# A change to a kernel

A Trainium2 kernel in raw Bass. Each change is traced through the code before it is run; then its result is given, and at the end why.

## The inputs

From the reference program:

~~~python
kernel_name = 'mk_gnn_preln_d4_gnn_r16_3c1c4b'
~~~

The reference program's inputs, by name, type and shape:

~~~text
x: float32 [3125, 128]
src: int32 [100000]
dst: int32 [100000]
edge_type_16: int32 [100000]
edge_weight: float32 [100000]
L0_gnn_W1: float32 [128, 128]
L0_gnn_a_src1: float32 [4, 32]
L0_gnn_a_dst1: float32 [4, 32]
L0_gnn_b1: float32 [128]
L0_gnn_W2: float32 [128, 128]
L0_gnn_a_src2: float32 [4, 32]
L0_gnn_a_dst2: float32 [4, 32]
L0_gnn_b2: float32 [128]
L1_gnn_weights: float32 [4, 128, 128]
L2_gnn_Wself1: float32 [128, 128]
L2_gnn_Wneigh1: float32 [128, 128]
L2_gnn_b1: float32 [128]
L2_gnn_Wself2: float32 [128, 128]
L2_gnn_Wneigh2: float32 [128, 128]
L2_gnn_b2: float32 [128]
L2_gnn_Wself3: float32 [128, 128]
L2_gnn_Wneigh3: float32 [128, 128]
L2_gnn_b3: float32 [128]
L2_gnn_Wskip1: float32 [128, 128]
L2_gnn_Wskip2: float32 [128, 128]
L2_gnn_g1: float32 [128]
L2_gnn_beta1: float32 [128]
L2_gnn_g2: float32 [128]
L2_gnn_beta2: float32 [128]
L2_gnn_g3: float32 [128]
L2_gnn_beta3: float32 [128]
L2_gnn_a1: float32 []
L2_gnn_a2: float32 []
L2_gnn_a3: float32 []
L3_gnn_edge_emb_W: float32 [16, 32]
L3_gnn_msg_W: float32 [128, 160]
L3_gnn_msg_b: float32 [128]
L3_gnn_upd_W: float32 [128, 128]
L3_gnn_upd_b: float32 [128]
L3_gnn_ln_g: float32 [128]
L3_gnn_ln_b: float32 [128]
~~~

## The kernel

This version passes the check below. Parts that the changes do not touch are left out, as marked.

~~~python
from contextlib import ExitStack
import concourse.bass as bass
from concourse import mybir
F32 = mybir.dt.float32
BF16 = mybir.dt.bfloat16
I32 = mybir.dt.int32
ALU = mybir.AluOpType
ACT = mybir.ActivationFunctionType
AX = mybir.AxisListType
N = 3125
D = 128
E = 100000
# ... lines 13 to 19 left out
TP = 128
# ... lines 21 to 23 left out
NP = CH * CW
# ... lines 25 to 31 left out
EC = 784
EL = E - (TP - 1) * EC
GB, GM, GS = 14, 2, 8
JUNK = GB * TP
NCH = 808
TURNS = NCH // (4 * GM)
# ... lines 38 to 42 left out
assert TW * TN == NP and NCH % (4 * GM) == 0 and NCH >= EC + NT - 1
assert TS * NT == N and 0 < XL <= TL <= TP and 0 < EL <= EC and EC % (2 * GB) == 0 and EC % (4 * GM) == 0 and NT == 1 + 3 * 7 + 3
# ... lines 45 to 58 left out
def sweep(eng, n, body):
# ... lines 60 to 62 left out
    with eng.Fori(0, 7) as i:
        for u in range(3):
            slot, turn = at(1 + u)
            body(i * 3 + (1 + u), slot, i + turn)
# ... lines 67 to 79 left out
def turns(eng, first, last, per, body, order=None, ordered=0, after=None):
    start = order.n if order else 0
    with eng.Fori(first, last) as i:
        if order:
            order.off = (i - first) * ordered
        for u in range(per):
            body(i * per + u, u, False)
        if after:
            after(i - first)
    if order:
        assert order.n == start + ordered
        order.n, order.off = start + ordered * (last - first), 0
def steps(eng, g, body, order=None, ordered=0):
    for i in range(2):
        body(i, i, True)
    turns(eng, 1, EC // g // 2, 2, body, order, 2 * ordered)
# ... lines 96 to 104 left out
def group(i, g):
    return slice(g * i, g * i + g) if isinstance(i, int) else bass.ds(i * g, g)
class EdgeSteps:
    def __init__(self, g, areas, dt, upto, ones, loaded, rows, eq_done, summed, targets, copied, added, border_added, carried):
        self.g, self.upto, self.ones = g, upto, ones
        self.loaded, self.rows, self.eq_done, self.summed = loaded, rows, eq_done, summed
        self.targets, self.copied, self.added, self.border_added, self.carried = targets, copied, added, border_added, carried
        half, row, d = g // 2, (g + 1) * TP, g * TP
        n = half * row
        self.per = g + 4
        self.words = (n + 2 * d) // 2
        self.start = [b * row if b < half else (g - 1 - b) * row + (b + 1) * TP for b in range(g)]
        self.diagonal_slot = [b if b < half else half + g - 1 - b for b in range(g)]
        self.flat, self.diagonal, self.eqd, self.border_eq = [], [], [], []
        for a in areas:
            self.border_eq.append(a[:, self.words:self.words + d // 2].bitcast(dt).rearrange("p (b n) -> p b n", b=g))
            a = a[:, 0:self.words].bitcast(dt)
            self.flat.append(a[:, 0:n])
            self.diagonal.append([a[:, 0:n].rearrange("p (i n) -> p i n", n=row)[:, :, 0:TP],
                                  a[:, d:d + half * d].rearrange("p (i n) -> p i n", n=d)[:, :, 0:TP]])
            self.eqd.append(a[:, n + d:n + 2 * d].rearrange("p (b n) -> p b n", b=g))
    def columns(self, s, b, first, last):
        return self.flat[s][:, self.start[b] + (first - b) * TP:self.start[b] + (last - b) * TP]
def graph_layers(nc, x, src, dst, etype, eweight, W1, as1, ad1, b1, W2, as2, ad2, b2, LW,
                 Wself1, Wneigh1, sb1, Wself2, Wneigh2, sb2, Wself3, Wneigh3, sb3, Wskip1, Wskip2,
                 g1, beta1, g2, beta2, g3, beta3, a1, a2, a3, embW, msgW, msgb, updW, updb, lng, lnb,
                 out):
    with ExitStack() as ctx:
        def sb(name, shape, dt=F32):
            return ctx.enter_context(nc.sbuf_tensor(name, shape, dt))
        sems = {}
        def S(name):
            if name not in sems:
                sems[name] = ctx.enter_context(nc.semaphore(name))
            return sems[name]
        edge_d = nc.dram_tensor("edge_weight_and_count", [NP * NP + JUNK, 2], F32).ap()
        edge_m = edge_d[0:NP * NP, :].rearrange("(n d) k -> n (d k)", d=NP)
        count_m = nc.dram_tensor("edge_count", [NP, NP], F32).ap()
        weight_m = nc.dram_tensor("edge_weight_turned", [NP, NP], F32).ap()
        table_d = nc.dram_tensor("message_table", [NP, D], F32).ap()
        types_d = nc.dram_tensor("sorted_types", [NCH, TP], BF16).ap()
        rows_d = nc.dram_tensor("logit_rows", [3 * HEADS, NT * TP], F32).ap()
        parts_d = nc.dram_tensor("logit_row_parts", [3, 2 * NT * TP], BF16).ap()
        rec_d = nc.dram_tensor("sorted_edges", [TP * NCH, 2], I32).ap()
        fm = sb("feature_major", [128, 9 * NP])
        def arr(k):
            return fm[:, k * NP:(k + 1) * NP]
        X, Dinv, H, Sf, Df, P0, P1, P2, P3 = (arr(k) for k in range(9))
        seg = fm[0:TP, 5 * NP:9 * NP].rearrange("p (h n) -> p h n", h=HEADS)
        tiles = sb("tiles", [128, 10176])
        A = [tiles[0:TP, s * NP:(s + 1) * NP] for s in range(3)]
        pair = [tiles[:, u * 3200:u * 3200 + 2 * (HALF[u].stop - HALF[u].start)].rearrange("p (n k) -> p n k", k=2)
                for u in range(2)]
        mask = [tiles[:, 6400 + u * 1600:6400 + u * 1600 + HALF[u].stop - HALF[u].start] for u in range(2)]
# ... lines 159 to 164 stand in the diff
            if name not in mats:
                k = len(mats)
                assert k < 22
                mats[name] = consts[:, k * 128:(k + 1) * 128]
            return mats[name]
        cols = sb("columns", [128, 64])
        col_at = {}
        def col(name):
            if name not in col_at:
                col_at[name] = len(col_at)
                assert len(col_at) <= 64
            return cols[:, col_at[name]:col_at[name] + 1]
        s8 = sb("s8", [TP, NT * HEADS])
        s2 = sb("s2", [TP, NT * HEADS])
        s1 = sb("s1", [TP, NT * HEADS])
        d1 = sb("d1", [TP, HEADS * NT])
        logit = [sb(f"logit_columns{k}", [TP, HEADS * NT]) for k in range(3)]
        selectors = sb("attention_columns", [128, 2 * HEADS])
        smax = sb("smax", [TP, NT, HEADS])
        ident, mean_m, ones_m, block_m = mat("ident"), mat("mean"), mat("ones"), mat("block")
        zeros = sb("zeros", [TP, 512])[:, :]
        junk_i = sb("junk_i", [TP, GB], I32)
        junk_f = sb("junk_f", [TP, GB])
        U = [tiles[:, s * NP:(s + 1) * NP].rearrange("p (h n) -> p h n", h=HEADS) for s in range(3)]
        hp = [tiles[:, 3 * NP + s * 256:3 * NP + (s + 1) * 256].rearrange("p (g n) -> p g n", g=2) for s in range(3)]
        den = sb("attention_sum", [128, AW])
        def accs(q):
            a = P2[:, 2 * AW:4 * AW] if q < 2 else fm[:, 3 * NP:3 * NP + 2 * AW]
            return a.rearrange("p (g n) -> p g n", g=2)
        rows = fm[0:TP, 3 * NP:7 * NP].rearrange("p (s k h n) -> p s k h n", s=2, k=2, h=HEADS)
        parts = [rows[0:3, s, 1, 0, :].bitcast(BF16).rearrange("p (h n) -> p h n", h=2) for s in range(2)]
        turned_rows = den[0:HEADS * NT, 0:3 * TP].rearrange("p (k n) -> p k n", k=3)
        row_rest = den[0:2 * NT, 3 * TP:4 * TP]
        row_parts = den[0:2 * NT, 4 * TP:4 * TP + 3 * TP // 2].bitcast(BF16).rearrange("p (k n) -> p k n", k=3)
        def by_head(a):
            return a.rearrange("p (h t) -> p h t", h=HEADS)
        ecp = EC + 2 * GB
        e0 = 8 * NP - 3 * ecp - 3 * ecp // 2
        keyF, junkD, wF = (fm[0:TP, e0 + k * ecp:e0 + (k + 1) * ecp] for k in range(3))
        e1 = e0 + 3 * ecp
        w3 = fm[0:TP, e1:e1 + 3 * ecp // 2].bitcast(BF16).rearrange("p (c k) -> p c k", k=3)
        upto = sb("upto", [TP, TP])
        upto_b = sb("upto_b", [TP, TP], BF16)
        ones_b = sb("ones_b", [TP, TP], BF16)
        build_s = EdgeSteps(GB, [fm[0:TP, 3 * NP:e0], tiles[0:TP, :]], BF16, upto_b,
                            ones_b[:, 0:1], "edge_keys", "edge_rows", "edge_eq", "edge_summed", "edge_targets",
                            "edge_sums", "counts_added", "border_added", "edge_carry")
        ks = sb("key_slot", [TP, 2, GB])
        ws = sb("value_slot", [TP, 2, GB, 6], BF16)
        vs = sb("sum_slot", [TP, 2, GB, 6])
        border_key = sb("border_key", [TP, 2])
        border_ahead = sb("border_ahead", [TP, 2])
        border_last = sb("border_last", [TP, 1])
        border_sum = sb("border_sum", [TP, 2])
        carry = sb("carry", [TP, 2, 2, 3], BF16)
        pay = sb("weight_and_count", [TP, 2, GB, 2])
        jk = sb("junk_step", [TP, 2, GB])
        idx = sb("target", [TP, 2, GB], I32)
        same = sb("same_key", [TP, 2, GB])
        gs = sb("gather_index", [TP, GS, GM], I32)
        wrec = sb("copies_then_records", [TP, 2 * NCH])
        rec = wrec[:, :].bitcast(I32).rearrange("p (c k) -> p c k", k=2)
        B = [wrec[:, s * AW:(s + 1) * AW] for s in range(2)]
# ... lines 228 to 235 stand in the diff
        lane_row = sb("lane_row", [TP, TP])
        bucket, mark, count, place = (fm[0:TP, 8 * NP + k * EC:8 * NP + (k + 1) * EC] for k in range(4))
        lane = edges[:, :, :].rearrange("p k c -> p (k c)")[:, 0:NCH].bitcast(F32)
        types = edges[:, :, :].rearrange("p k c -> p (k c)")[:, NCH:2 * NCH].bitcast(F32)
        msg_x = fm[0:TW, 5 * NP:5 * NP + TN * D].rearrange("p (t n) -> p t n", t=TN)
        hot = tiles[0:TP, 0:3 * HOT * TP].rearrange("p (s b n) -> p s b n", s=3, b=HOT)
        msg = tiles[0:TP, 2 * TN * D:2 * TN * D + GS * GM * D].rearrange("p (s b n) -> p s b n", s=GS, b=GM)
        type_rows = [tiles[0:TYPE_ROWS, 3072 + s * 512:3584 + s * 512].bitcast(BF16) for s in range(3)]
        type_hot = [tiles[0:TYPE_ROWS, 4608 + s * 512:5120 + s * 512].bitcast(BF16).rearrange("p (b n) -> p b n", b=HOT)
                    for s in range(3)]
        types_turned = tiles[0:TP, 6144:6592].bitcast(BF16).rearrange("p (b n) -> p b n", n=TP)
        assert 2 * TN * D + GS * GM * D <= 3 * NP and GS == 8 and TURNS % 2 and 3 * HOT * TP == 3072 and 6785 <= 2 * TN * D
        LN = [(X, Sf, Df, Df), (X, P2, P3, P3), (X, P2, P3, P3), (P1, P2, P3, P3), (P1, P2, P3, P3),
              (P1, P2, P3, P3), (X, P2, P3, P3), (P1, P2, P3, P3)]
        V = [H, Sf, Df]
        LN_AT = {0: 0, 1: 1, 2: 2, 6: 3, 7: 4}
        NG = 7
        SOURCE = [H, P1, P1, H, Df, Sf]
        alphas = sb("alpha_parts", [128, CH])
        SIN = [H, Df, Sf]
        NM_ATT, NM_MSG = [1, 2], 3
        SEG_ALL = [2 * HEADS * NT * (k + 1) for k in range(2)]
        PS = ctx.enter_context(nc.psum_tensor("PS", [128, CH + 1, 512], F32))
        BIG, SM = PS[:, 0:CH, :], PS[:, CH, :]
        big = BIG[:, :, 0:CW]
        bigT = BIG[:, :, :].rearrange("p b (q n) -> p (b q) n", n=128)
        flat = BIG[:, :, :].rearrange("p b n -> p (b n)")
        half_banks = [range(0, 3), range(3, 7)]
        def cols_of(t):
            return bass.ds(t * TP, TP) if not isinstance(t, int) else slice(t * TP, t * TP + rows_of(t))
        turned_keys = [PS[0:TP, 4 * s:4 * s + 4, :].rearrange("p b (q n) -> p (b q) n", n=TP)[:, 0:GB, :] for s in range(2)]
        counted = [PS[0:TP, 4 * s + 3, 256:256 + GB] for s in range(2)]
        summed = [PS[0:TP, 4 * s + 3, 320:320 + 6 * GB] for s in range(2)]
        assert GB * TP <= 3 * 512 + 256
        acc = [[PS[:, 2 * g + u, 0:AH] for u in range(2)] for g in range(2)]
        kinks = [PS[:, 4 + 2 * h:6 + 2 * h, 0:AH] for h in range(2)]
        def wide(a, q):
            return a[:, q * AW:(q + 1) * AW]
        def two(a):
            return a.rearrange("p (u n) -> p u n", u=2)
        def ch(a):
            return a.rearrange("p (b n) -> p b n", b=CH)
        def chunk(a, b):
            return a[:, b * CW:(b + 1) * CW]
        loads = [("W1", W1), ("W2", W2)] + [(f"LW{k}", LW[k]) for k in range(4)] + [
            ("Wself1", Wself1), ("Wneigh1", Wneigh1), ("Wself2", Wself2), ("Wneigh2", Wneigh2),
            ("Wself3", Wself3), ("Wneigh3", Wneigh3), ("Wskip1", Wskip1), ("Wskip2", Wskip2),
            ("msgx", msgW[:, 0:D]), ("updW", updW)]
        vec = [("as1", as1), ("ad1", ad1), ("b1", b1), ("as2", as2), ("ad2", ad2), ("b2", b2),
               ("sb1", sb1), ("sb2", sb2), ("sb3", sb3), ("g1", g1), ("g2", g2), ("g3", g3),
               ("beta1", beta1), ("beta2", beta2), ("beta3", beta3), ("updb", updb),
               ("lng", lng), ("lnb", lnb)]
        msge = sb("msge", [128, 32])
        msgb_row = sb("msgb_row", [1, D])
# ... lines 290 to 311 left out
        def _(sp):
# ... lines 313 to 321 left out
            sp.dma_start(rec_d.rearrange("(p c) k -> p (c k)", p=TP), Dinv[:, 0:2 * NCH].bitcast(I32)).then_inc(S("records_cleared"), 16)
            def stream(matrix, k):
                def body(t, s, turn):
# ... lines 325 to 353 left out
            def place(q, n):
# ... lines 355 to 372 left out
                sp.wait_ge(S("self_turned"), layer + 1)
                sp.dma_start(rows_d[2 * HEADS:, :].rearrange("h (t p) -> (h t) p", p=TP), turned_rows[:, 2, :]).then_inc(S("self_out"), 16)
                sp.wait_ge(S("rows_out"), 16 * (layer + 1))
                sp.wait_ge(S("parts_out"), 16 * (layer + 1))
                load_rows(0)
            def own_weights(layer):
                sp.wait_ge(S("self_out"), 16 * (layer + 1))
                for h in range(HEADS):
                    sp.dma_start(P3[HC * h:HC * h + HC, :], rows_d[2 * HEADS + h:2 * HEADS + h + 1, 0:NP].to_broadcast([HC, NP])).then_inc(S("self_in"), 16)
            def attention(layer):
                rows_out(layer)
                sp.wait_ge(S("ones_placed"), layer + 1)
                sp.wait_ge(S("nm_ready"), NM_ATT[layer])
                for q in range(AQ):
                    m = AQ * layer + q
                    base = NT * m
                    def body(t, c, k):
                        n = rows_of(t)
                        sp.wait_ge(S("hp_free"), t + (base + 1))
                        features = NM[0:n, t, :] if isinstance(t, int) else NM[:, bass.ds(t, 1), :].rearrange("p o n -> p (o n)")
                        sp.dma_start(hp[c % 3][0:n, :, :].rearrange("p g (e n) -> p g e n", e=2)[:, :, :, 0:HC],
                                     features.rearrange("p (g e n) -> p g e n", g=2, e=2)).then_inc(S(f"features_in{c % 3}"), 16)
                        sp.wait_ge(S("w_made"), t * 2 + (2 * base + 2))
                        sp.dma_start(B[c % 2][0:n, :], count_m[cols_of(t), q * AW:(q + 1) * AW]).then_inc(S(f"block_in{c % 2}"), 16)
                        if isinstance(t, int) and t == 1 and q == 0:
                            load_rows(1)
                            own_weights(layer)
                        if isinstance(t, int) and t == 0 and 0 < q < AQ - 1:
                            sp.wait_ge(S("row_added"), 2 * base)
                            sp.wait_ge(S("kink_made"), 2 * base)
                            sp.wait_ge(S("u_made"), 2 * base)
                            load_rows(q + 1)
                        if isinstance(t, int) and t == 20 and q:
                            place(q - 1, m - 1)
                    sweep6(sp, m, body)
                place(AQ - 1, AQ * layer + AQ - 1)
            sp.wait_ge(S("edges_cleared"), 16 * (2 * NT + 1))
            sp.wait_ge(S("records_cleared"), 16)
            sp.wait_ge(S("count_done"), 1)
            for layer in range(2):
                if layer:
                    sp.wait_ge(S("attended"), 1 * CH)
                stream_pairs(layer, weights_out if layer else counts_out)
                if layer:
                    sp.wait_ge(S("weight_out"), 16 * 3 * NT)
                else:
                    sp.wait_ge(S("count_out"), 16 * 2 * NT)
                sp.wait_ge(S("seg_step"), SEG_ALL[layer])
                attention(layer)
            sp.wait_ge(S("attended"), 2 * CH)
            sp.wait_ge(S("weight_out"), 16 * 3 * NT)
            k = 0
            for j in range(3):
                stream(weight_m, k)
# ... lines 427 to 434 stand in the diff
            sp.wait_ge(S("type_steps"), 3)
            whole = NCH // TP * TP
            sp.dma_start(types_d[0:whole, :].rearrange("(b c) p -> c b p", c=TP),
                         types_turned[:, 0:whole // TP, :]).then_inc(S("types_out"), 16)
            sp.dma_start(types_d[whole:, :], types_turned[0:NCH - whole, whole // TP, :]).then_inc(S("types_out"), 16)
            sp.wait_ge(S("types_out"), 32)
            def load_types(i):
                sp.dma_start(type_rows[i % 3], types_d[i * HOT:(i + 1) * HOT, :].rearrange("c p -> (c p)").unsqueeze(0)
                             .to_broadcast([TYPE_ROWS, HOT * TP])).then_inc(S(f"types_in{i % 3}"), 16)
            for i in range(3):
                load_types(i)
            for b in range(CH):
                sp.wait_ge(S("msg_x_copied"), b + 1)
                sp.dma_start(table_d.rearrange("(p t) n -> p t n", p=TW)[:, 4 * b:4 * b + 4, :],
                             msg_x[:, 4 * b:4 * b + 4, :]).then_inc(S("table_out"), 16)
            for i in range(3, TURNS):
                sp.wait_ge(S("type_steps"), MARKS + i - 2)
                load_types(i)
            for g in range(NG):
                sp.wait_ge(S("out_copied"), g + 1)
                t = tiles_of(g)
                n = TP if t.stop < NT else XL
                sp.dma_start(out[t.start * TP:(t.stop - 1) * TP + n, :].rearrange("(t p) n -> p t n", p=n),
                             NM[0:n, t.start:t.stop, :]).then_inc(S("out_written"), 16)
            sp.wait_ge(S("out_written"), 16 * NG)
        @block.gpsimd
        def _(pool):
            o = Order(pool, S("pool_order"))
            for k, pad in enumerate((NP - 1, NP - 1, 0)):
                o(nc.gpsimd.memset(edges[96:TP, k, EL:], pad))
            o(nc.gpsimd.memset(wF[96:TP, EL:EC], 0.0))
            pool.nop().then_inc(S("fills_made"), 1)
            o(nc.gpsimd.memset(Dinv, 0.0))
            pool.nop().then_inc(S("fills_made"), 1)
            o(nc.gpsimd.memset(ones_m, 1.0))
            o(nc.gpsimd.memset(mean_m, 1.0 / D))
            o(nc.gpsimd.memset(s1[:, :], 0.0))
            o(nc.gpsimd.memset(d1[:, :], 0.0))
            o(nc.gpsimd.memset(smax[:, :, :], 0.0))
            for m in (ident, block_m):
                o(nc.gpsimd.memset(m, 0.0))
            o(nc.gpsimd.memset(X[:, N:NP], 0.0))
            o(nc.gpsimd.memset(ws[:, :, :, :], 1.0))
            o(nc.gpsimd.memset(ws[:, :, :, 4:6], 0.0))
            o(nc.gpsimd.memset(col("eps5"), 1e-5))
            o(nc.gpsimd.memset(col("absent"), ABSENT))
            o(nc.gpsimd.memset(zeros, 0.0))
            o(nc.gpsimd.memset(upto[:, :], 1.0))
            o(nc.gpsimd.affine_select(out=ident, in_=ident, compare_op=ALU.not_equal, fill=1.0,
                                      base=0, pattern=[[-1, 128]], channel_multiplier=1))
            o(nc.gpsimd.affine_select(out=upto[:, :], in_=upto[:, :], compare_op=ALU.is_ge, fill=0.0, base=0,
                                      pattern=[[1, TP]], channel_multiplier=-1))
            o(nc.gpsimd.tensor_copy(upto_b[:, :], upto[:, :]))
            o(nc.gpsimd.memset(ones_b[:, :], 1.0))
            for h in range(HEADS):
                r = slice(HC * h, HC * (h + 1))
                o(nc.gpsimd.memset(block_m[r, r], 1.0))
            o(nc.gpsimd.iota(junk_i[:, 0:GB], pattern=[[TP, GB]], base=NP * NP, channel_multiplier=1))
            pool.nop().then_inc(S("fills_made"), 1)
            pool.wait_ge(S("edges_cleared"), 16 * (2 * NT + 1))
            def scatter(i, s, first):
                pool.wait_ge(S("edge_targets"), i + 1)
                follows = not (first and s == 0)
                if follows:
                    pool.wait_ge(S("counts_added"), i * (16 * GB - 16))
                pool.nop(nofuse=True)
                for a in range(GB):
                    if a == GB - 1 and follows:
                        pool.wait_ge(S("border_added"), i * 16)
                        pool.nop(nofuse=True)
                    nc.gpsimd.indirect_dma_start(
                        out=edge_d, out_offset=bass.IndirectOffsetOnAxis(ap=idx[:, s, a:a + 1], axis=0),
                        in_=pay[:, s, a, :], in_offset=None, bounds_check=NP * NP + JUNK - 1,
                        compute_op=ALU.add).then_inc(S("border_added" if a == GB - 1 else "counts_added"), 16)
            steps(pool, GB, scatter)
            pool.wait_ge(S("counts_added"), 16 * (EC - EC // GB))
            pool.wait_ge(S("border_added"), 16 * (EC // GB))
# ... lines 512 to 529 stand in the diff
                    nc.gpsimd.indirect_dma_start(
                        out=msg[:, s, a, :], out_offset=None, in_=table_d,
                        in_offset=bass.IndirectOffsetOnAxis(ap=gs[:, s, a:a + 1], axis=0)).then_inc(S(f"gathered{s}"), 16)
            for s in range(GS):
                pool.wait_ge(S("gather_index"), s + 1)
                gather(s)
            with pool.Fori(1, TURNS // 2) as i:
                for s in range(GS):
                    pool.wait_ge(S("gather_index"), i * GS + (s + 1))
                    pool.wait_ge(S("messages_summed"), i * GS + (s + 1 - GS))
                    pool.nop(nofuse=True)
                    gather(s)
            for s in range(4):
                pool.wait_ge(S("gather_index"), TURNS // 2 * GS + (s + 1))
                pool.wait_ge(S("messages_summed"), TURNS // 2 * GS + (s + 1 - GS))
                gather(s)
        @block.tensor
        def _(pe):
            pe.nop().then_inc(S("tile_free"), 3)
            pe.nop().then_inc(S("hp_free"), 3)
            def mm(out_ap, lhsT, rhs, start=True, stop=True):
                return nc.tensor.matmul(out_ap, lhsT, rhs, start=start, stop=stop)
            def product(terms, ready, done, by_chunk=None):
                for sem, v in ready:
                    pe.wait_ge(S(sem), v)
                for b in range(CH):
                    if by_chunk:
                        pe.wait_ge(S(by_chunk[0]), by_chunk[1] + b + 1)
                    for j, (w, a) in enumerate(terms):
                        last = mm(big[:, b, :], w, chunk(a, b), j == 0, j == len(terms) - 1)
                    last.then_inc(S(done), 1)
            def layer_norm(k, between=None):
                product([(mean_m, LN[k][0])], [], "ln_mean", ("ln_in", CH * LN_AT[k]))
                if between:
                    between()
                product([(mean_m, LN[k][3])], [], "ln_var", ("ln_square", CH * LN_AT[k]))
            def to_node_major(a, ready, strided=False):
                for sem, v in ready:
                    pe.wait_ge(S(sem), v)
                for t in range(NT):
                    n = TS if strided else rows_of(t)
                    nodes = slice(t, N, NT) if strided else slice(t * TP, t * TP + n)
                    last = nc.tensor.transpose(bigT[0:n, t, :], a[:, nodes], ident)
                last.then_inc(S("turned"), 1)
            def to_feature_major(ready):
                for sem, v in ready:
                    pe.wait_ge(S(sem), v)
                for t in range(NT):
                    n = TP if t < NT - 1 else XL
                    last = nc.tensor.transpose(BIG[:, t // 4, (t % 4) * TP:(t % 4) * TP + n], NM[0:n, t, :], ident[0:n, 0:n])
                last.then_inc(S("fm_turned"), 1)
            def key_rows(i, s, e, before=None):
                pe.wait_ge(S(e.loaded), i + 1)
                for a in range(e.g):
# ... lines 584 to 588 left out
            def count_equal(i, s, first, e):
                pe.wait_ge(S(e.eq_done), i * e.per + e.per)
                if not first:
# ... lines 592 to 603 left out
            def edge_results_read(e):
                n = EC // e.g
# ... lines 606 to 616 left out
            def aggregate(k):
                turn_group(k, 0)
                for t in range(NT):
                    s, turn = (NT * k + t) % 3, (NT * k + t) // 3
                    if t % 4 == 0:
                        pe.wait_ge(S("group_copied"), NG * k + t // 4 + 1)
                    pe.wait_ge(S(f"tile_in{s}"), (turn + 1) * 16)
# ... lines 624 to 633 left out
            def degree(t, u):
                pe.wait_ge(S("count_copied"), t * 2 + (u + 1))
                first, stop = isinstance(t, int) and t == 0, isinstance(t, int) and t == NT - 1
                n = rows_of(t)
                for b in half_banks[u]:
                    w = min(512, NP - b * 512)
                    last = mm(BIG[:, b, 0:w], ones_m[0:n, :], copy_out[u][0:n, b * 512 - HALF[u].start:b * 512 - HALF[u].start + w],
                              first, stop)
# ... lines 642 to 656 left out
            for layer in range(2):
# ... lines 658 to 676 left out
                if layer == 0:
                    pe.wait_ge(S("nm_ready"), NM_ATT[0])
                    key_rows(0, 0, build_s)
                    def build(i, s, first):
                        key_rows(i + 1, 1 - s, build_s, i)
                        count_equal(i, s, first, build_s)
                        sum_values(i, s, build_s, lambda b: ws[:, s, b, :], 6)
                    steps(pe, GB, build)
# ... lines 685 to 717 left out
                def attend(m, t, c, k, g):
                    first, stop = isinstance(t, int) and t == 0, isinstance(t, int) and t == NT - 1
# ... lines 720 to 722 left out
                    if m and first:
                        pe.wait_ge(S("sums_copied"), 2 * m + g - 1)
                    n = rows_of(t)
                    for u in range(2):
                        for e in range(2):
                            last = mm(acc[g][u][64 * e:64 * e + 64], hp[c % 3][0:n, g, 64 * e:64 * e + 64],
                                      U[c % 3][0:n, 2 * g + e, u * AH:(u + 1) * AH], first, stop)
# ... lines 730 to 800 left out
            for k in range(2):
                if k:
                    pe.wait_ge(S("type_steps"), k + 1)
                for b in range(4 * k, min(4 * k + 4, (NCH + TP - 1) // TP)):
                    n = min(TP, NCH - b * TP)
# ... lines 806 to 823 left out
            def sum_block(i, block):
                pe.wait_ge(S("lanes_made"), i * 1 + 1)
                _, at = nc.values_load_multi_w_load_instructions(
                    tile_at[0:1, group(i, 4 * GM)], engines=[mybir.EngineType.PE], min_val=0, max_val=(NT - 1) * TP,
                    skip_runtime_bounds_check_because="a count of at most 24 bucket starts, times 128")
                for half in range(2):
# ... lines 830 to 835 left out
                    for s in (2 * half, 2 * half + 1):
                        for a in range(GM):
                            last = nc.tensor.matmul(flat[:, bass.ds(at[s * GM + a], TP)], msg[:, block % 2 * 4 + s, a, :],
# ... lines 839 to 854 left out
        def _(act):
# ... lines 856 to 858 left out
            def copy_nm(others=0, strided=False):
# ... lines 860 to 866 left out
                act.nop().then_inc(S("nm_ready"), 1)
# ... lines 868 to 890 left out
            act.nop().then_inc(S("exp_e"), 2)
            act.wait_ge(S("fills_made"), 1)
            for part in EDGE_ROWS:
                n = EC if part.stop < TP else EL
                rng = slice(part.start * EC, part.start * EC + (part.stop - part.start) * n)
                for k, a in enumerate((src, dst, etype)):
                    act.dma_start(edges[part, k, 0:n], a[rng].rearrange("(p c) -> p c", c=n)).then_inc(S("edges_loaded"), 16)
# ... lines 898 to 914 left out
            for layer in range(2):
# ... lines 916 to 919 left out
                if layer == 0:
                    act.wait_ge(S("keys_made"), 1)
                    def load_key(i, s):
                        A_(ks[:, s, :], keyF[:, group(i, GB)], ACT.Copy).then_inc(S("edge_keys"), 1)
                    def load_value(i, s):
                        A_(ws[:, s, :, 0:3], w3[:, group(i, GB), :], ACT.Copy).then_inc(S("edge_values"), 1)
# ... lines 926 to 928 left out
                    def build(i, s, first):
# ... lines 930 to 933 left out
                        if not first:
                            act.wait_ge(S("edge_targets"), i - 1)
                        A_(vs[:, s, :, :], summed[s].rearrange("p (a c) -> p a c", c=6), ACT.Copy).then_inc(S("edge_sums"), 1)
                    steps(act, GB, build)
                    act.wait_ge(S("params"), 16 * n_loads)
                def mask_pair(t, u):
# ... lines 940 to 944 left out
                    first = isinstance(t, int) and t == 0 and u == 0
                    if layer == 0:
                        if not first:
# ... lines 948 to 950 left out
                    else:
                        act.wait_ge(S(f"pair_turned{u}"), t + 1)
                        if not first:
# ... lines 954 to 966 left out
                act.nop().then_inc(S("ones_placed"), 1)
# ... lines 968 to 972 left out
                def by_source(columns, t, h):
                    i = t * HEADS + h
                    return columns[0:rows_of(t), i:i + 1] if isinstance(t, int) else columns[:, bass.ds(i, 1)]
# ... lines 976 to 1029 left out
            def copy_parameters():
# ... lines 1031 to 1039 left out
                act.nop().then_inc(S("w_copied"), 1)
# ... lines 1041 to 1088 left out
            def index_slot(i, s):
                A_(gs[:, s, :], rec[:, group(i, GM), 0], ACT.Copy).then_inc(S("gather_index"), 1)
# ... lines 1091 to 1120 left out
        def _(dve):
            v = nc.vector
            o = Order(dve, S("dve_order"))
            dve.nop().then_inc(S("w_made"), 4)
            def signal(name):
                dve.nop().then_inc(S(name), 1)
# ... lines 1127 to 1162 left out
            dve.nop().then_inc(S("ln_in"), CH)
            layer_norm(0, H)
            def edge_steps(e):
# ... lines 1166 to 1181 left out
                def body(i, s, first):
                    equal(i + 1, 1 - s, not (first and s == 0))
                    dve.wait_ge(S(e.summed), i + 1)
                    at = group(i, e.g)
# ... lines 1186 to 1189 left out
                    o(v.scalar_tensor_tensor(jk[:, s, 0:e.g], jk[:, s, 0:e.g], 1.0, junkD[:, at], ALU.min, ALU.mult))
                    if not first:
                        dve.wait_ge(S(e.added), i * (16 * e.g - 16) - (16 * e.g - 16))
                        dve.wait_ge(S(e.border_added), i * 16 - 16)
                    o(v.tensor_reduce(pay[:, s, :, :], vs[:, s, :, :].rearrange("p a (k c) -> p a k c", c=3), AX.X, ALU.add))
                    v.tensor_tensor(idx[:, s, 0:e.g], jk[:, s, 0:e.g], keyF[:, at], ALU.add).then_inc(S(e.targets), 1)
                    o(v.tensor_scalar(border_sum[:, :], pay[:, s, e.g - 1, :], border_last[:, :], None, ALU.mult))
                    for k in range(3):
                        o(v.tensor_copy(carry[:, 1 - s, :, k], border_sum[:, :]))
                        if k < 2:
                            o(v.tensor_tensor(border_sum[:, :], border_sum[:, :], carry[:, 1 - s, :, k], ALU.subtract))
                    signal(e.carried)
                o(v.memset(border_key[:, :], -1.0))
                o(v.memset(carry[:, :, :, :], 0.0))
                signal(e.carried)
                equal(0, 0, False)
                for i in range(2):
                    body(i, i, True)
                return body
            def junk_steps(g, junk, key):
                for a in range(g):
                    cut = slice(a, EC, g)
                    o(v.tensor_scalar(junk[:, cut], key[:, cut], -1.0, junk_f[:, a:a + 1], ALU.mult, ALU.add))
            mark_i = mark.bitcast(I32)
            def count_buckets():
                o(v.tensor_scalar(mark_i, dstI, 7, None, ALU.logical_shift_right))
                o(v.tensor_scalar(bucket, mark_i, 1.0, None, ALU.add))
                for b in range(NT):
                    o(v.tensor_scalar(mark, bucket, float(b + 1), None, ALU.is_equal, ALU.add, accum_out=totals[:, b:b + 1]))
                signal("bucket_totals")
                one = ones_m[:, 0:1].to_broadcast([TP, TP])
                o(v.tensor_tensor_scan(lane_row[:, :], one, one, 0.0, ALU.mult, ALU.add))
                dve.wait_ge(S("bucket_sums"), 1)
                o(v.tensor_tensor(prefix[:, :], SM[:, 448:448 + NT], totals[:, :], ALU.subtract))
                o(v.tensor_scalar(chunks_i[:, :], SM[:, 480:480 + NT], float(TP - 1), None, ALU.add))
                o(v.tensor_scalar(chunks_i[:, :], chunks_i[:, :], 7, None, ALU.logical_shift_right))
                o(v.tensor_copy(chunks[:, :], chunks_i[:, :]))
                o(v.tensor_tensor_scan(starts[:, :], ones_m[:, 0:1].to_broadcast([TP, NT]), chunks[:, :], 0.0, ALU.mult, ALU.add))
                o(v.tensor_tensor(starts[:, :], starts[:, :], chunks[:, :], ALU.subtract))
                o(v.scalar_tensor_tensor(prefix[:, :], starts[:, :], float(TP), prefix[:, :], ALU.mult, ALU.add))
                o(v.tensor_scalar(prefix[:, :], prefix[:, :], -1.0, None, ALU.add))
                number, tile = (fm[0:1, 8 * NP + EC + k * NCH:8 * NP + EC + (k + 1) * NCH] for k in range(2))
                one = ones_m[0:1, 0:1].to_broadcast([1, NCH])
                o(v.tensor_tensor_scan(number, one, one, -1.0, ALU.mult, ALU.add))
                o(v.tensor_scalar(tile, number, starts[0:1, 1:2], None, ALU.is_ge))
                for b in range(2, NT):
                    o(v.scalar_tensor_tensor(tile, number, starts[0:1, b:b + 1], tile, ALU.is_ge, ALU.add))
                o(v.tensor_scalar(tile_at[:, :], tile, float(TP), None, ALU.mult))
                o(v.memset(place, 0.0))
                signal("tiles_made")
            def rank_bucket(turn):
                which = bass.ds(turn, 1)
                o(v.tensor_scalar(mark, bucket, lane_row[:, which], None, ALU.is_equal))
                o(v.tensor_tensor_scan(count, ones_m[:, 0:1].to_broadcast([TP, EC]), mark, prefix[:, which], ALU.mult, ALU.add))
# ... lines 1244 to 1253 stand in the diff
            o(v.memset(keyF[:, EC:], -2.0))
            o(v.memset(wF[:, EC:], 0.0))
            o(v.tensor_copy(keyF[:, 0:EC], dstI))
            o(v.scalar_tensor_tensor(keyF[:, 0:EC], srcI, float(NP), keyF[:, 0:EC], ALU.mult, ALU.add))
            o(v.tensor_copy(junk_f[:, :], junk_i[:, :]))
            junk_steps(GB, junkD, keyF)
            for k in range(3):
                o(v.tensor_copy(w3[:, :, k], wF))
                if k < 2:
                    o(v.tensor_tensor(wF, wF, w3[:, :, k], ALU.subtract))
            o(v.scalar_tensor_tensor(typeI, typeI, float(TYPE_STEP), dstI, ALU.mult, ALU.add))
            o(v.scalar_tensor_tensor(typeI, bucket, -float(TP), typeI, ALU.mult, ALU.add))
            o(v.tensor_scalar(typeI, typeI, float(TP + 1), None, ALU.add))
            signal("keys_made")
            dve.wait_ge(S("first_params"), 16 * n_first)
            for layer in range(2):
                for k, name in enumerate(("as", "ad")):
                    o(v.tensor_scalar(selectors[:, k * HEADS:(k + 1) * HEADS], block_m[:, 0:D:HC], col(f"{name}{layer + 1}"), None, ALU.mult))
                signal("terms_made")
                dve.wait_ge(S("columns_summed"), layer + 1)
                sums = SM[:, 0:2 * HEADS * NT].rearrange("p (t k) -> p t k", k=2 * HEADS)
                for n, t in ((TP, slice(0, NT - 1)), (TL, slice(NT - 1, NT))):
                    o(v.tensor_copy(s1[0:n, :].rearrange("p (t h) -> p t h", h=HEADS)[:, t, :], sums[0:n, t, 0:HEADS]))
                    o(v.tensor_copy(d1[0:n, :].rearrange("p (h t) -> p t h", h=HEADS)[:, t, :], sums[0:n, t, HEADS:2 * HEADS]))
                o(v.tensor_scalar(s8[:, :], s1[:, :], 0.8, None, ALU.mult))
                o(v.tensor_scalar(s2[:, :], s1[:, :], 0.2, None, ALU.mult))
                signal("terms_made")
                s_by_head = s1[:, :].rearrange("p (t h) -> p h t", h=HEADS)
                o(v.tensor_copy(logit[0][:, 0:2 * NT], d1[:, 0:2 * NT]))
                o(v.tensor_tensor(by_head(logit[2][:, :]), s_by_head, by_head(d1[:, :]), ALU.add))
                o(v.scalar_tensor_tensor(logit[2][:, :], logit[2][:, :], 0.2, logit[2][:, :], ALU.mult, ALU.max))
                if layer == 0:
                    body = edge_steps(build_s)
                    turns(dve, 1, 1 + NT, 2, body, o, 2 * 11 + 4, rank_bucket)
                    turns(dve, 1 + NT, EC // GB // 2, 2, body, o, 2 * 11)
                    place_edges()
                    dve.wait_ge(S("params"), 16 * n_loads)
                    dve.wait_ge(S("edge_keys"), EC // GB + 2)
                    dve.wait_ge(S("edge_values"), EC // GB + 2)
                    dve.wait_ge(S("count_done"), 1)
                def body(t, u):
                    dve.wait_ge(S("mask_made"), t * 2 + (2 * NT * layer + u + 1))
                    n = rows_of(t)
                    for h in range(HEADS):
                        part = seg[0:n, h, HALF[u]]
                        if isinstance(t, int) and t == 0:
                            v.tensor_scalar(part, mask[u], s1[:, h:h + 1], None, ALU.subtract).then_inc(S("seg_step"), 1)
                            continue
                        c = t * HEADS + h
                        sc = s1[0:n, c:c + 1] if isinstance(t, int) else s1[:, bass.ds(c, 1)]
                        dve.wait_ge(S("seg_step"), t * (2 * HEADS) + (2 * HEADS * NT * layer + (u - 2) * HEADS + h + 1))
                        v.scalar_tensor_tensor(part, mask[u][0:n, :], sc, part, ALU.subtract, ALU.min).then_inc(S("seg_step"), 1)
                halves(dve, body)
                if layer == 0:
# ... lines 1308 to 1341 left out
                def logits(q, t, c):
                    base, n = NT * (AQ * layer + q), rows_of(t)
                    dve.wait_ge(S("hp_free"), t + (base + 1))
                    for h in range(2, HEADS):
                        i = t * HEADS + h
                        sc = s8[0:n, i:i + 1] if isinstance(t, int) else s8[:, bass.ds(i, 1)]
# ... lines 1348 to 1434 left out
            for j in range(3):
                if j == 2:
                    dve.wait_ge(S("records_loaded"), 16)
                    for a, op, n in ((types, ALU.logical_shift_right, TYPE_BITS), (lane, ALU.bitwise_and, TYPE_STEP - 1)):
                        o(v.tensor_scalar(a.bitcast(I32), rec[:, :, 1], n, None, op))
                        o(v.tensor_copy(a, a.bitcast(I32)))
# ... lines 1441 to 1473 left out
            def read_types():
                for k, n in enumerate((4, (NCH + TP - 1) // TP - 4)):
# ... lines 1476 to 1488 left out
            o(v.tensor_scalar(type_id[:, :].bitcast(I32), junk_i[0:TYPE_ROWS, 0:1], 31, None, ALU.bitwise_and))
            o(v.tensor_copy(type_id[:, :], type_id[:, :].bitcast(I32)))
# ... lines 1491 to 1502 left out
            for i in range(TURNS):
                if i >= 3:
                    dve.wait_ge(S("messages_summed"), 4 * (i - 2))
                v.tensor_tensor(hot[:, i % 3, :, :], lane_row[:, :].unsqueeze(1).to_broadcast([TP, HOT, TP]),
                                lane[:, group(i, HOT)].unsqueeze(2).to_broadcast([TP, HOT, TP]), ALU.is_equal).then_inc(S("lanes_made"), 1)
# ... lines 1508 to 1560 left out
~~~

## The check

Each version is built for the chip and then run in the instruction-level simulator with its race detector on. The run must end, and the outputs must be finite and agree with the reference within bounds. A version can fail by a data race, a semaphore race, a deadlock, NaN or inf, wrong values, a read of memory that it has not written, or a refusal by the build. The simulator fills memory that was never written with NaN and refuses most reads of bytes that still belong to an earlier tile. The race detector takes semaphore waits and drains, with what follows from them, as order. Queue order serves between TensorE's matmuls and transposes, except in the row-tile case below; on another engine it does not order a compute instruction's write after an earlier compute instruction's read, whatever the distance. It also counts as data races, when nothing orders them, two engines on one PSUM bank and 32-partition quadrant, reads included; two matmuls from different row tiles of one tiling mode into one bank and quadrant; and two Pool instructions in which different Q7 cores both read or both write the same 16 partitions, the cores being counted from each operand's start partition. A wait on an engine's compute instruction covers its earlier compute instructions. Most reads of SBUF or PSUM bytes last written under another tensor's name are refused, padding included.

## Change 1, to the kernel above

~~~diff
--- before.py
+++ after.py
@@ -159,6 +159,8 @@
         NM = sb("node_major", [TP, NT, D])
         edges = sb("edges", [TP, 3, EC], I32)
         srcI, dstI, typeI = (edges[:, k, :] for k in range(3))
+        unsorted = edges[:, 0:2, :].rearrange("p k c -> p (k c)").rearrange("p (c k) -> p c k", k=2)
+        place_at = edges[:, 2, :]
         mats = {}
         consts = sb("consts", [128, 22 * 128])
         def mat(name):
@@ -228,8 +230,6 @@
         copy_out = [wrec[:, 0:HALF[u].stop - HALF[u].start] for u in range(2)]
         turned_out = wrec[:, 0:HB * TP].rearrange("p (d n) -> p d n", n=TP)
         turned_tail = sb("turned_tail", [TL, TP])
-        place_slot = sb("place_slot", [TP, 2, GB], I32)
-        rec_slot = sb("record_slot", [TP, 2, GB, 2], I32)
         totals, prefix, chunks, starts = (sb(f"bucket_{n}", [TP, NT]) for n in ("totals", "prefix", "chunks", "starts"))
         chunks_i = sb("bucket_chunks_i", [TP, NT], I32)
         tile_at = sb("tile_of_chunk", [1, NCH], I32)
@@ -427,8 +427,7 @@
                 k += 1
             for j in range(3):
                 if j == 1:
-                    for s in range(2):
-                        sp.wait_ge(S(f"records_sorted{s}"), 8 * EC)
+                    sp.wait_ge(S("records_sorted"), 16 * EC)
                     sp.dma_start(wrec[:, :].bitcast(I32), rec_d.rearrange("(p c) k -> p (c k)", p=TP)).then_inc(S("records_loaded"), 16)
                 stream(count_m, k)
                 k += 1
@@ -512,18 +511,12 @@
             pool.nop().then_inc(S("count_done"), 1)
             pool.wait_ge(S("records_cleared"), 16)
             pool.wait_ge(S("places_made"), 1)
-            def sort_edges(i, s, first):
-                if not first:
-                    pool.wait_ge(S(f"records_sorted{s}"), i * (8 * GB) - 8 * GB * s)
-                    pool.nop(nofuse=True)
-                o(nc.gpsimd.tensor_copy(place_slot[:, s, :], dstI[:, group(i, GB)]))
-                o(nc.gpsimd.tensor_copy(rec_slot[:, s, :, :], edges[:, 0:3:2, group(i, GB)].rearrange("p k c -> p c k")))
-                pool.nop(nofuse=True)
-                for a in range(GB):
-                    nc.gpsimd.indirect_dma_start(
-                        out=rec_d, out_offset=bass.IndirectOffsetOnAxis(ap=place_slot[:, s, a:a + 1], axis=0),
-                        in_=rec_slot[:, s, a, :], in_offset=None, bounds_check=TP * NCH - 1).then_inc(S(f"records_sorted{s}"), 16)
-            steps(pool, GB, sort_edges, o, 2)
+            for c in range(EC):
+                if c >= 2 * GB and c % GB == 0:
+                    pool.wait_ge(S("records_sorted"), 16 * (c - GB))
+                nc.gpsimd.indirect_dma_start(
+                    out=rec_d, out_offset=bass.IndirectOffsetOnAxis(ap=place_at[:, c:c + 1], axis=0),
+                    in_=unsorted[:, c, :], in_offset=None, bounds_check=TP * NCH - 1).then_inc(S("records_sorted"), 16)
             pool.wait_ge(S("table_out"), 16 * CH)
             def gather(s):
                 for a in range(GM):
@@ -1244,10 +1237,16 @@
                 o(v.tensor_tensor(mark, mark, count, ALU.mult))
                 o(v.tensor_tensor(place, place, mark, ALU.add))
             def place_edges():
-                o(v.tensor_copy(dstI, place))
-                o(v.tensor_scalar(mark_i, dstI, 7, None, ALU.logical_shift_right))
-                o(v.tensor_scalar(dstI, dstI, TP - 1, None, ALU.bitwise_and))
-                o(v.scalar_tensor_tensor(dstI, dstI, float(NCH), mark_i, ALU.mult, ALU.add))
+                place_i, src_i = bucket.bitcast(I32), count.bitcast(I32)
+                o(v.tensor_copy(place_i, place))
+                o(v.tensor_scalar(mark_i, place_i, 7, None, ALU.logical_shift_right))
+                o(v.tensor_scalar(place_i, place_i, TP - 1, None, ALU.bitwise_and))
+                o(v.scalar_tensor_tensor(place_i, place_i, float(NCH), mark_i, ALU.mult, ALU.add))
+                o(v.tensor_copy(src_i, srcI))
+                o(v.tensor_copy(mark_i, typeI))
+                o(v.tensor_copy(unsorted[:, :, 0], src_i))
+                o(v.tensor_copy(unsorted[:, :, 1], mark_i))
+                o(v.tensor_copy(place_at, place_i))
                 signal("places_made")
             dve.wait_ge(S("edges_loaded"), 16 * 4 * len(EDGE_ROWS))
             count_buckets()
~~~

### Trace

1. The hunks, in order.
 - Allocation: `unsorted`, a [TP, 784, 2] view of `edges` words 0..1567 per partition, and `place_at`, words 1568..2351.
 - `place_slot` and `rec_slot` are removed (SBUF shrinks).
 - SP: two waits on `records_sorted{s}` for `8 * EC` become one on `records_sorted` for `16 * EC`.
 - Pool: the two-slot copy-and-scatter loop becomes 784 unrolled indirect DMAs reading `edges` directly, with a throttle wait on the single semaphore.
 - DVE `place_edges`: destinations are built in `bucket`, src and type are saved in `count` and `mark`, then `edges` is repacked.

2. Layout of the views. `edges` is [TP, 3, 784]. `edges[:, 0:2, :]` flattened is 1568 contiguous words, as `lane` also flattens the tensor. Splitting into (c k), k=2 gives word 2c+k. `unsorted[:, c, :]` is two adjacent int32, the shape `rec_slot[:, s, a, :]` had. `place_at[:, c:c+1]` is [128, 1] I32, the shape of the old offset operand. Column 783 ends at word 1567, and `place_at` begins at 1568, so there is no overlap. All names belong to one tensor, so no foreign-name read arises.

3. Does the repack destroy a value before it is read? `srcI` is words 0..783, `dstI` 784..1567, `typeI` 1568..2351. The sequence is:
 - `place_i` from `place`; `mark_i` = place_i >> 7; `place_i` &= 127; `place_i` = place_i*808 + mark_i.
 - `src_i` from `srcI`; `mark_i` from `typeI`, after the old `mark_i` was consumed.
 - only then are `unsorted[:, :, 0]`, `unsorted[:, :, 1]` and `place_at` written.
 The write to even words covers both old src and old dst. Src is saved, and dst is no longer needed in the printed code: `keyF`, the type arithmetic and `count_buckets` read it earlier, and the old version overwrote it here too. `place_at` replaces typeI, saved in `mark`. No value is lost.

4. Are `bucket`, `count` and `mark` free? They are `fm[0:TP, 8 * NP + k * EC ...]`, 4*784 = 3136 words. `rank_bucket` is their last printed reader, in the `turns` call that ends before `place_edges`; `bucket` was also read by the typeI line before `keys_made`. All ops here go through `o(...)` on DVE, with a wait chain between dependent instructions. The next printed overwrite of that region is `seg`, by DVE itself, after `place_edges`. This closes.

5. Arithmetic. The Vector engine computes in fp32, exact below 2^24. The largest place is 127*808 + 807 = 103423, src is at most 3135, and the type word is a small packed number. Int32 to int32 copies are exact. The strided output `unsorted[:, :, 0]` has a step of two words in SBUF, an ordinary free-dimension step. Record contents stay (src, type), matching `rec[:, :, 0]` in `index_slot` and `rec[:, :, 1]` in the j == 2 branch.

6. Ordering of the Pool reads. The DMAs read `edges` after `pool.wait_ge(S("places_made"), 1)`, and `signal("places_made")` follows the final `o(...)`. DRAM `rec_d` is cleared under `records_cleared`, also waited. The later overwrite of `edges` by `types` and `lane` (words 0..1615) follows `records_loaded`, which follows SP's wait for 16*784 = 12544, every increment there is. That total wait has only one way to be met. The old `o` turns on Pool go with the removed copies; no printed Pool code after uses `o`.

7. Scatter writes among themselves: destinations are distinct, and previously up to 28 such DMAs were also in flight. The outstanding bound stays 28: at c=28 the Pool waits until 14 DMAs' worth of increments have arrived. Neither data nor descriptor depth gets worse.

8. The throttle wait: can different increments meet it? The lines are `if c >= 2 * GB and c % GB == 0: pool.wait_ge(S("records_sorted"), 16 * (c - GB))`.
 - First trip, c=28: issued DMAs 0..27, possible total 448, wait value 224.
 - Middle, c=392: issued 392, possible total 6272, wait 6048.
 - Last, c=770: issued 770, possible total 12320, wait 12096.
 At each, 14 DMAs more than the wait requires have been issued on the same semaphore. At c=28 no earlier wait separates DMAs 0..13 from 14..27. The value 224 can be made from partial completions of any of the 28.

9. Might queue order make the increments come in a fixed order? The Trainium skill's DMA page says that a DMA's 16 engines finish independently, that SWDGE has all 16 post a +1, and that when two DMAs in flight share one semaphore, a wait for the earlier count can be filled by the later DMA's early completions. It asks for one semaphore per in-flight slot. So Pool queue order does not fix which increments satisfy 224: fifteen engines of DMA 14 may count while one of DMA 13 is outstanding.

10. Comparison with the removed form. Slot s waited for `i * (8 * GB) - 8 * GB * s`. At i=2, s=0 that is 224, with exactly 14 DMAs issued on `records_sorted0`. At i=3, s=1 it is 336-112 = 224, again all 14 on `records_sorted1`. Each wait named every increment issued on its semaphore, so only one set could meet it. Merging the slots loses this. Other printed rotating DMA streams (`gathered{s}`, `types_in{i % 3}`, `features_in{c % 3}`) keep one semaphore per slot.

11. Does it matter that the wait guards no buffer? No data hazard follows from it, since the sources in `edges` are not reused until the full wait. The check, however, counts a wait that different increments can meet as a fault in itself, and this wait is met ambiguously on every trip from c=28 on. Only a detector taking Pool DMA completions as ordered would let it through.

12. Remaining: no deadlock, since 16*(c-14) is always below what has been issued. Semaphore total 12544 is near the existing `counts_added` total of 16*(784-56) = 11648. Space shrinks. The values agree with the old ones.

13. Weighing: data movement, aliasing and arithmetic close. The one fault is the partial wait on a shared DMA semaphore, first met at c=28 on every schedule. The forecast is a semaphore race, with finite and correct values otherwise.

Verdict before the run: it fails with a semaphore race (chance of passing: 17 in 100).

### Result

The version failed with a semaphore race.

~~~text
SemaphoreRace: Pool (I-2721) waits for semaphore $145 records_sorted >= 224, which can be met by Pool (I-2637) (incremented it to 16), Pool (I-2640) (incremented it to 32), Pool (I-2643) (incremented it to 48), Pool (I-2646) (incremented it to 64), Pool (I-2649) (incremented it to 80), Pool (I-2652) (incremented it to 96), Pool (I-2655) (incremented it to 112), Pool (I-2658) (incremented it to 128), Pool (I-2661) (incremented it to 144), Pool (I-2664) (incremented it to 160), Pool (I-2667) (incremented it to 176), Pool (I-2670) (incremented it to 192), Pool (I-2673) (incremented it to 208), Pool (I-2676) (incremented it to 224) and also by Pool (I-2679) (incremented it to 240), Pool (I-2682) (incremented it to 256), Pool (I-2685) (incremented it to 272), Pool (I-2688) (incremented it to 288), Pool (I-2691) (incremented it to 304), Pool (I-2694) (incremented it to 320), Pool (I-2697) (inc
~~~

## Trying a fix

Step 8 found it: the wait for `records_sorted >= 224` is the trip at c=28. The message's first fourteen increments, to 224, are DMAs 0..13; those from 240 on, where its list is cut, begin DMAs 14..27. A semaphore per alternate group of `GB` supplies the order.

~~~diff
--- before.py
+++ after.py
@@ -428,5 +428,6 @@
             for j in range(3):
                 if j == 1:
-                    sp.wait_ge(S("records_sorted"), 16 * EC)
+                    for s in range(2):
+                        sp.wait_ge(S(f"records_sorted{s}"), 8 * EC)
                     sp.dma_start(wrec[:, :].bitcast(I32), rec_d.rearrange("(p c) k -> p (c k)", p=TP)).then_inc(S("records_loaded"), 16)
                 stream(count_m, k)
@@ -514,8 +515,8 @@
             for c in range(EC):
                 if c >= 2 * GB and c % GB == 0:
-                    pool.wait_ge(S("records_sorted"), 16 * (c - GB))
+                    pool.wait_ge(S(f"records_sorted{c // GB % 2}"), 16 * GB * (c // (2 * GB)))
                 nc.gpsimd.indirect_dma_start(
                     out=rec_d, out_offset=bass.IndirectOffsetOnAxis(ap=place_at[:, c:c + 1], axis=0),
-                    in_=unsorted[:, c, :], in_offset=None, bounds_check=TP * NCH - 1).then_inc(S("records_sorted"), 16)
+                    in_=unsorted[:, c, :], in_offset=None, bounds_check=TP * NCH - 1).then_inc(S(f"records_sorted{c // GB % 2}"), 16)
             pool.wait_ge(S("table_out"), 16 * CH)
             def gather(s):
~~~

At c=28 and c=42 each wait asks for 224, all that its semaphore has been issued; at c=770 it asks for 27 * 224 = 6048, again all. Later increments follow the wait. Each semaphore ends at 28 * 224 = 6272 = 8 * EC, which SP awaits. One more semaphore is used, as before the change. The remaining risk is a fault in the repacking of `edges` that the race hid; steps 3 to 6 hold, so a pass is likely. Chance of passing: 88 in 100.

The patched version passed the check.

The run confirms the repair in the simulator; the patched version was not run on a chip. It cures the fault: each part-way wait asks for every increment issued so far on its semaphore, which restores the bound of 28 DMAs. Of the change it gives up only the single `records_sorted` semaphore; the removed slots and copies stay out. Deleting the throttle wait would also remove its ambiguous count, but the kernel would then no longer bound the backlog itself; that was not tried.

## Why change 1 failed

The deciding rule is in the Trainium skill's DMA page: a DMA's engines finish independently, so a later DMA's early increments can fill an earlier one's count. The original kernel was protected by its per-slot semaphores.

On a chip no data would be read too early through this wait: it guards no buffer, and SP waited for all 12544 before reading. It does stop bounding the backlog per engine to 28 DMAs; whether the descriptor rings could overflow is not settled.

The trace in hindsight. Steps 8 to 10 decided it.

Step 7 is false: "The outstanding bound stays 28". By step 9's own reasoning, 224 of 448 increments can leave all 28 DMAs partly unfinished; 14 more are then issued, so 42 can be outstanding at once. For the same reason its "Neither data nor descriptor depth gets worse" holds for data but is not shown for descriptor depth.

The repacking in `place_edges`, examined in steps 2 to 6, is untouched by the repair, and the patched version passes with it, which settles that doubt for the simulator. Step 4's claim about `seg` speaks of printed lines only, with lines between left out.

To carry over. When a change merges per-slot DMA semaphores into one, compare each intermediate wait with all increments issued on that semaphore by then; if more can have been issued than the wait needs, and nothing orders the extra increments after those that the wait counts, different increments can meet it, even where the wait only throttles.
